# A change to a kernel

A Trainium2 kernel in raw Bass. Each change is traced through the code before it is run; then its result is given, and at the end why.

## The inputs

From the reference program:

~~~python
kernel_name = 'mk_decoder_postln_d2_seqx_r4_0ffa7b'
~~~

The reference program's inputs, by name, type and shape:

~~~text
x: float32 [4, 512, 512]
ctx_1024: float32 [4, 512, 256]
L0_attn_input_ln_w: float32 [512]
L0_attn_w_in: float32 [2048, 512]
L0_attn_conv_w: float32 [1024, 1, 4]
L0_attn_conv_b: float32 [1024]
L0_attn_w_x: float32 [160, 1024]
L0_attn_dt_ln_w: float32 [128]
L0_attn_b_ln_w: float32 [16]
L0_attn_c_ln_w: float32 [16]
L0_attn_w_dt: float32 [1024, 128]
L0_attn_b_dt: float32 [1024]
L0_attn_A_log: float32 [1024, 16]
L0_attn_D_skip: float32 [1024]
L0_attn_w_out: float32 [512, 1024]
L0_attn_pre_ff_ln_w: float32 [512]
L0_attn_w_gate: float32 [1408, 512]
L0_attn_w_up: float32 [1408, 512]
L0_attn_w_down: float32 [512, 1408]
L0_xattn_in_proj_w: float32 [512, 256]
L0_xattn_conv_w: float32 [512, 4]
L0_xattn_conv_b: float32 [512]
L0_xattn_x_proj_w: float32 [48, 512]
L0_xattn_dt_proj_w: float32 [512, 16]
L0_xattn_dt_proj_b: float32 [512]
L0_xattn_A_log: float32 [512, 16]
L0_xattn_D: float32 [512]
L0_ffn_gate_weight: float32 [8, 512]
L0_ffn_w_gate: float32 [8, 352, 512]
L0_ffn_w_up: float32 [8, 352, 512]
L0_ffn_w_down: float32 [8, 512, 352]
L0_ffn_sw_gate: float32 [704, 512]
L0_ffn_sw_up: float32 [704, 512]
L0_ffn_sw_down: float32 [512, 704]
L1_attn_w_norm: float32 [512]
L1_attn_w_qkv: float32 [512, 6144]
L1_attn_w_out: float32 [2048, 512]
L1_attn_pm: float32 [2, 32, 16, 64]
L1_xattn_Wq: float32 [128, 256]
L1_xattn_bq: float32 [128]
L1_xattn_Wk: float32 [128, 256]
L1_xattn_bk: float32 [128]
L1_ffn_router_weight: float32 [64, 512]
L1_ffn_router_bias: float32 [64]
L1_ffn_expert_bias: float32 [64, 512]
~~~

## The kernel

This version passes the check below. Parts that the changes do not touch are left out, as marked.

~~~python
import concourse.bass as bass
from concourse import mybir
from contextlib import ExitStack
P = 128
SEQS, TOK, HID = 4, 512, 512
KC = HID // P
TT = TOK // P
DI, NST, RANK, TAPS = 1024, 16, 128, 4
UC = DI // P
CTX, DIB, RANKB = 256, 512, 16
CC = CTX // P
ROWSB = 64
FF = 1408
FA = FF // P
EXP, FE, FS = 8, 352, 704
SHARED = -(-FS // P)
ROUTED = EXP * FE // P
FC = SHARED + ROUTED
MIXED = [c for c in range(ROUTED) if c * P // FE != (c * P + P - 1) // FE]
PASSES = [(0, 8), (8, 18), (18, FC)]
HIDMAX = FA
HEADS, DH, SEG = 32, 64, 4
FOLDS = HEADS * DH // P
EXR = 64
NSLOT, SLOT = 4, 1024
NHB = 3
BC = 2 * NST
HOP, SLACK, LOAD = 0.15, 0.4, 4.5
EPS, EPS_LN = 1e-6, 1e-5
EPS_SEG = 1.1920929e-07
NEG = -3.0e38
_PACK = [("in_ln", KC), ("pre_ln", KC), ("conv_bA", UC), ("conv_wA", UC * TAPS), ("dt_bA", UC),
# ... lines 33 to 37 left out
COL = {}
PACK = 0
# ... lines 40 to 42 left out
UNITS = 3 * SEQS
PER = {"h_mm": 20, "h_up": 12, "h_conv": 12, "h_u": 12, "h_th": 20, "h_gz": UC, "h_tr": 3, "h_sq": KC, "h_stat": KC,
       "h_xn": KC, "h_rstd": 3, "h_bsq": 2, "h_tstat": 1, "h_bstat": 1, "h_tn": 2, "h_bcf": 1, "h_bc": 4,
       "h_done": 3, "delta": 3, "hx_in": 16, "ctx_in": 16, "tctx_in": 16, "x_in": 16, "out_done": 16 * TT,
       "mm": KC, "x1": KC, "resid": 1, "xn": KC, "sq": 5, "stat": 1, "rstd": 8, "xe": 16, "bst": 10, "nrm": 4 * TT,
       "v": 4, "lv": 7, "vpart": 12, "down": 28, "gt": FA + FC, "gu": FA + FC, "th": FA + FC, "sg": FA + FC, "hid": FA + FC, "su": ROUTED,
       "cwb": ROUTED, "nat": 5, "gz": TT, "g1": TT, "g2": TT, "route": 2, "rt": 12, "ft": 9, "rexp": 1,
       "cw": 1, "cwt": 1, "cwr": 2, "qk": 2, "qk_sb": 2, "en": TT, "en_max": TT, "en_exp": TT, "en_t": TT, "att": TT,
       "en_rec": TT, "en_sc": TT, "score": 1, "sg_s": 5, "sg_p": 1, "seg_exp": 1, "att_t": 1, "att_sb": 1, "fexp": 1, "wm": 2,
       "wt_t": 1, "wt": 1, "xs": TT, "bn": 2, "y": TT, "res_t": 1}
def span(t, k):
    return (0, FA) if t == "ffn_down" else [x for x in PASSES if x[0] <= k < x[1]][0]
def plan():
    nodes = {}
    def put(rank, task, engine, us, *after):
        nodes[task, engine] = (rank, us, [a if len(a) == 3 else a + (0,) for a in after if a])
    def chain(rank, task, parts, *after):
        for engine, us in parts:
            put(rank, task, engine, us, *after)
            after = ((task, engine),)
        return after[0]
    for q in range(UNITS):
        b, first = q // 3, NST * q
        last = (("sb", first - 2, 0), "dve") if q else None
        ready = (("c_bc", b, 0), "dve") if q % 3 == 0 else (("p_bs", b, 0), "dve")
        for k in range(4):
            after = [(("dt_mm", q, k - 1), "act")] if k else [last, ready, (("sa", first - 2, 0), "act") if q else None]
            chain(15, ("dt_mm", q, k), [("pe", 0.9), ("act", 1.45)], *after)
        put(15, ("dt_exp", q, 0), "act", 3.2, (("dt_mm", q, 3), "act"))
        chain(15, ("dt_b", q, 0), [("dve", 1.45), ("act", 1.9)], (("dt_exp", q, 0), "act"),
              (("sb", first - 2, 0), "pool") if q else None)
        put(50, ("dt_c", q, 0), "dve", 9.2, (("dt_b", q, 0), "act"), (("sb", first - 1, 0), "dve") if q else None)
        put(40, ("dt_c", q, 0), "act", 2.8, (("dt_c", q, 0), "dve", -2.2))
        put(40, ("dt_c", q, 0), "pool", 0.2, (("dt_c", q, 0), "dve", -4.5))
        put(10, ("dt_c", q, 0), "pe", 0.3, (("dt_mm", q, 3), "act"), (("sb", first - 1, 0), "dve") if q else None)
        for n in range(first, first + NST):
            back = (("sb", n - 1, 0), "dve") if n > first else (("dt_c", q, 0), "dve")
            prev = (("sa", n - 1, 0), "dve") if n > first else back
            put(10, ("sa", n, 0), "pe", 0.65, back, (("dt_c", q, 0), "pe"))
            put(91, ("sa", n, 0), "dve", 4.45 + 2.3 * (n == first), back,
                (("sa", n - 1, 0), "act") if n > first else (("dt_c", q, 0), "act"),
                (("fin", q - 1, 0), "dve") if q and n == first else None)
            if n < first + NST - 1:
                put(40, ("sa", n, 0), "act", 2.85, prev)
            put(91, ("sb", n, 0), "dve", 4.55 if n < first + NST - 1 else 2.3, (("sa", n, 0), "dve"), (("sa", n, 0), "pe"),
                (("sb", n - 2, 0), "pool") if n - 2 >= first else None)
            put(40, ("sb", n, 0), "pool", 4.6, (("sa", n + 1, 0), "dve") if n < first + NST - 1 else (("sb", n, 0), "dve"))
        put(85, ("fin", q, 0), "dve", 5.3 if q % 3 else 3, (("sb", first + NST - 1, 0), "pool"),
            (("p_gz", b, 2 * UC - 1), "dve") if q % 3 else None)
    for b in range(SEQS):
        put(60, ("c_load", b, 0), "act", 0.1, (("p_mm", b - 1, 2 * UC - 1), "pe") if b >= 2 else
            (("c_mm", 0, 3), "pe") if b else None)
        for n in range(4):
            put(60, ("c_mm", b, n), "pe", 1.8, (("c_ev", b, n - 1), "dve") if n else (("c_load", b, 0), "act", 4),
                (("p_gz", b - 1, 2 * UC - 1), "dve") if b else None, (("gate", b - 2, 0), "dve") if b >= 2 else None)
            chain(60, ("c_ev", b, n), [("act", 0.75), ("dve", 2.6)], (("c_mm", b, n), "pe"))
            chain(60, ("c_th", b, n), [("act", 0.6), ("dve", 0.7)], (("c_ev", b, n), "dve"))
        chain(60, ("c_bc", b, 0), [("pe", 3.6), ("dve", 2.1)], (("c_th", b, 3), "dve"),
              (("sb", NST * (3 * b - 2) - 1, 0), "dve") if b else None)
        put(20, ("hx_load", b, 0), "act", 0.1, (("t_sq", b - 1, 0), "pool") if b else None,
            (("t_rs", b - 1, 0), "dve") if b else None)
        for k in range(KC):
            chain(20, ("p_sq", b, k), [("act", 0.6), ("pe", 0.9)], (("hx_load", b, 0), "act", 6),
# ... lines 106 to 155 left out
        def downs(kind, lo, hi, *after):
            for k in range(lo, hi):
                put(30, (kind + "_down", b, k), "pe", 3.6, ((kind + "_ev", b, hi - 1), "dve"),
                    ((kind + "_down", b, k - 1), "pe") if k > lo else None)
            put(30, (kind + "_down", b, k), "dve", 2.9, ((kind + "_down", b, k), "pe"), *after)
            return (kind + "_down", b, k), "dve"
        def norm(n, at, us):
            chain(30, ("ln", b, n), [("dve", us), ("act", 1.9)], at)
            chain(30, ("ln_y", b, n), [("dve", 2.8)], (("ln", b, n), "act"))
            if n:
                chain(30, ("ln_t", b, n), [("pe", 3.6), ("act", 2.4)], (("ln_y", b, n), "dve", -0.6))
            return ("ln_t" if n else "ln_y", b, n), "act" if n else "dve"
# ... lines 168 to 222 left out
def schedule():
# ... lines 224 to 227 left out
    for k, (_, _, after) in nodes.items():
        for t, e, _ in after:
            users.setdefault((t, e), []).append(k)
    ready = {"pe": [], "act": [], "dve": [], "pool": []}
    for k in nodes:
        if not left[k]:
# ... lines 234 to 237 left out
    def start(x):
        at, (task, engine) = x
        if engine == "pe" and lender(task) and len(lent) >= NSLOT:
            at = max(at, end.get((lent[-NSLOT], "pe"), 1e9) + LOAD)
        return max(at, free[engine])
    while any(ready.values()):
        best = {e: min(start(x) for x in r) for e, r in ready.items() if r}
        engine = min(best, key=lambda e: best[e])
        limit = best[engine] + SLACK
        pick = min((x for x in ready[engine] if start(x) <= limit), key=lambda x: (nodes[x[1]][0], spot[x[1]]))
        begin, k = start(pick), pick[1]
        ready[engine].remove(pick)
        if engine == "pe" and lender(k[0]):
            lent.append(lender(k[0]))
        end[k] = free[engine] = begin + nodes[k][1]
        order[engine].append(k[0])
        for u in users.get(k, ()):
            left[u] -= 1
            if not left[u]:
                ready[u[1]].append((max(end[t, e] + lag + HOP for t, e, lag in nodes[u][2]), u))
    return order
SIGNALS = (
    [f"slot{i}" for i in range(NSLOT)] + ["pk_in", "memz", "pm_in", "aneg", "set"] +
    ["x_in", "hx_in", "ctx_in", "tctx_in", "out_done"] +
    ["h_stat", "h_mm", "h_tr", "h_tstat", "h_bstat", "h_dtm", "b_row", "c_row",
     "h_sq", "h_ln", "h_rstd", "h_up", "h_th", "h_bsq", "dt_abs", "dt_exp", "dt_log", "da",
     "h_xn", "h_tap", "h_conv", "h_u", "h_gz", "h_tn", "h_bcf", "h_bc", "dt_one", "dt_res", "delta",
     "dbu", "scan", "hc", "h_y", "h_done", "firsts", "acc"] +
    ["mm", "gt", "gu", "fold", "folded", "down", "stat", "nat", "res_t", "route", "cwt", "cwb", "qk", "en", "en_t", "score",
     "att_t", "wt_t",
     "sq", "ln", "rstd", "th", "rexp", "qk_sb", "en_exp", "seg_exp", "att_sb", "fexp", "xs",
     "x1", "xn", "sg", "su", "hid", "v", "lv", "vpart", "xe", "bst", "nrm", "gz", "g1", "g2", "rt", "cw", "cwr", "en_max",
     "en_rec", "en_sc", "sg_s", "sg_p", "ft", "wm", "wt", "bn", "y", "resid", "att"])
def build(nc, pack, w_in, w_x, w_bc, w_dt, x_in_w, x_proj_w, x_dt_w, w_out, w_fgu, w_fdn, w_egu, w_edn,
          w_qk, ebias, w_qo, pm, xT, ctxT, out):
    f32, f32r, u32 = mybir.dt.float32, mybir.dt.float32r, mybir.dt.uint32
    ALU, ACT, AX = mybir.AluOpType, mybir.ActivationFunctionType, mybir.AxisListType
    with ExitStack() as ctx:
        def sb(name, shape, dt=f32):
            return ctx.enter_context(nc.sbuf_tensor(name, shape, dt))
        s = {n: ctx.enter_context(nc.semaphore(n)) for n in SIGNALS}
        every = range(min(x.num for x in s.values()), max(x.num for x in s.values()) + 1)
        ps = ctx.enter_context(nc.psum_tensor("ps", [P, 8, 512], f32))
        pk = sb("pk", [P, PACK])
        wseg = sb("wseg", [P, KC, P])
        pseg = sb("pseg", [P, HID])
        sel = sb("sel", [P, BC], f32r)
        selE = sb("selE", [64, ROUTED * 4], f32r)
        selM = sb("selM", [64, len(MIXED), P], f32r)
        eb = sb("eb", [EXR, HID])
        cwr = sb("cwr", [64, TOK], f32r)
# ... lines 289 to 291 left out
        yb2 = sb("yb", [P, 2, 4, TOK])
        dl = sb("dl", [P, 4, TOK])
        du = sb("du", [P, 4, TOK])
        ya = sb("ya", [P, 4, TOK])
        da = sb("da", [P, 2, 4 * TOK])
        hb = sb("hb", [P, NHB, 4 * TOK])
        hr_ = sb("hr", [P, TOK])
        tn = sb("tn", [P, TOK])
        bcf = sb("bcf", [BC, TOK])
        bct = sb("bct", [P, TOK], f32r)
        X = sb("X", [P, KC, TOK])
        V = sb("V", [P, KC, TOK])
        T1 = sb("T1", [P, KC, TOK])
        T2 = sb("T2", [P, KC, TOK])
        R = sb("R", [P, TOK])
        hid = sb("hid", [P, HIDMAX, TOK])
        sm = sb("sm", [P, 72])
        def c(name, i=0, n=1, parts=P):
            return pk[0:parts, COL[name] + i:COL[name] + i + n]
        def dav(i):
            return da[:, i, :].rearrange("p (c t) -> p c t", t=TOK)
        def hbv(i):
            return hb[:, i, :].rearrange("p (c t) -> p c t", t=TOK)
        ident, ones = c("ident", 0, P), c("ones", 0, P)
# ... lines 316 to 325 left out
        S = hid[:, 8, :]
        aT = hid[:, 9, :]
        th = T1[:, 0:2, :]
        def yb(b):
            return yb2[:, b % 2]
        def cx(b):
            return hid[:, 0:CC, :] if b < 2 else V[:, 0:CC, :]
        def htc(b):
            return hid[:, 2:4, :] if b < 2 else V[:, 2:4, :]
        at = {"sm": 0, "hid": 0}
        def small(n, home="sm"):
            at[home] += n
            return (sm if home == "sm" else hid[:, 10, :])[:, at[home] - n:at[home]]
        def small3(e, home="sm"):
            return small(TT * e, home).rearrange("p (t e) -> p t e", e=e)
# ... lines 341 to 353 left out
        def wide(ap, n):
            return ap.unsqueeze(1).to_broadcast([ap.shape[0], n, ap.shape[-1]])
# ... lines 356 to 358 left out
        def of(name, b, v):
            return s[name], PER[name] * b + v
# ... lines 361 to 402 left out
        with nc.Block(no_gpsimd_drain=True) as block:
# ... lines 404 to 427 left out
            def _(pe):
                used = [0]
                def slot():
                    k = used[0]
                    used[0] += 1
                    pe.wait_ge(s[f"slot{k % NSLOT}"], 16 * (k // NSLOT + 1))
                    return ring[:, k % NSLOT, :]
                cur = {}
                def down(b, k, lo, hi, done):
                    if (k - lo) % 2 == 0:
                        cur["down"] = slot()
                    base = (k - lo) % 2 * HID
                    pe.wait_ge(*of("hid", b, done + hi - lo))
                    for e in range(TT):
                        i = pe.matmul(ps[:, e, :], hid[:, k - lo, e * P:(e + 1) * P], cur["down"][:, base:base + HID],
                                      start=(k == lo), stop=(k == hi - 1 and done > 0))
                        if k == hi - 1:
                            i.then_inc(s["down"], 1)
                    if (k - lo) % 2 == 1 and k < hi - 1:
                        i.then_inc(s["fold"], 1)
                def brow(n):
                    u, m = divmod(n, NST)
                    se, bc = (selr, bcr) if u % 3 else (selx, bcx)
                    pe.matmul(ps[:, 5, :], se[:, m:m + 1].to_broadcast([2 * BC, P]), bc, start=True, stop=True)\
                        .then_inc(s["b_row"], 1)
                for t, b, n in order["pe"]:
                    if t == "p_sq":
                        if n == 0:
                            pe.wait_ge(*of("h_bc", b, 2))
                        pe.wait_ge(*of("h_sq", b, n + 1))
                        pe.matmul(ps[:, 6, :], ones, ht[:, n % 2, :], start=(n == 0), stop=(n == KC - 1))\
                            .then_inc(s["h_stat"], 1)
                    elif t == "p_mm":
# ... lines 461 to 466 left out
                        if 2 <= n < UC:
                            pe.wait_ge(*of("h_conv", b, 4 + n - 1))
                        elif n == UC:
                            pe.wait_ge(*of("h_bcf", b, 1))
                        elif n == UC + 1:
                            pe.wait_ge(*of("h_rstd", b, 3))
                        elif n >= 2 + UC:
                            pe.wait_ge(*of("h_gz", b, n - 1 - UC))
                        for k in range(KC):
                            if n == 0:
                                pe.wait_ge(*of("h_xn", b, k + 1))
                            o = (n % 2) * KC * P + k * P
                            i = pe.matmul(ps[:, 4 + 2 * (n % 2), :], cur["w"][:, o:o + P], hx[:, k, :],
                                          start=(k == 0), stop=(k == KC - 1))
                        i.then_inc(s["h_mm"], 1)
                    elif t == "p_bc":
                        if n == 0:
                            cur["x"] = slot()
                            pe.wait_ge(*of("h_u", b, 4 + UC))
                        for k in range(4 * n, 4 * n + 4):
                            i = pe.matmul(ps[:, 4, :], cur["x"][:, k * P:(k + 1) * P], ucv[:, k, :],
# ... lines 488 to 493 left out
                    elif t == "p_bb":
                        if n == 0:
                            cur["x"] = slot()
                            pe.wait_ge(*of("h_tn", b, 2))
                        for k in range(4 * n, 4 * n + 4):
                            i = pe.matmul(ps[0:BC, 4, :], cur["x"][:, k * BC:(k + 1) * BC], ucv[:, k, :],
# ... lines 500 to 507 left out
                    elif t == "c_mm":
                        if n == 0:
                            cur["c"] = slot()
                            pe.wait_ge(*of("ctx_in", b, 16))
                            if b:
                                pe.wait_ge(*of("h_gz", b - 1, UC))
                        else:
                            pe.wait_ge(*of("h_conv", b, n))
                        for k in range(CC):
                            o = (n * CC + k) * P
# ... lines 518 to 520 left out
                    elif t == "c_bc":
                        w = slot()
                        pe.wait_ge(*of("h_conv", b, 4))
                        for k in range(4):
                            pe.wait_ge(*of("h_u", b, k + 1))
                            i = pe.matmul(ps[0:ROWSB, 6, :], w[:, k * ROWSB:(k + 1) * ROWSB], yb(b)[:, k, :],
                                          start=(k == 0), stop=(k == 3))
                        i.then_inc(s["h_tr"], 1)
                    elif t == "dt_mm":
                        q, a = b, b % 3 - 1
                        if n == 0:
                            cur["d"] = slot()
                            if a >= 0:
                                pe.wait_ge(*of("h_tn", q // 3, 2))
                            else:
                                pe.wait_ge(*of("h_bc", q // 3, 2))
                            if q:
                                pe.wait_ge(s["dbu"], NST * q)
# ... lines 539 to 543 left out
                    elif t == "dt_c":
                        pe.wait_ge(s["dt_abs"], 4 * b + 4)
                        if b % 3 == 1:
                            pe.wait_ge(*of("h_bc", b // 3, 4))
                        brow(NST * b)
                    elif t == "sa":
# ... lines 550 to 557 left out
                    elif t == "fold":
                        w = slot()
                        if n == 0:
                            pe.wait_ge(s["set"], 1)
                            pe.wait_ge(*of("h_gz", 0, UC))
                        for m in range(KC):
                            pe.matmul(ps[:, m, 8 * n:8 * n + 8], w[:, m * P:(m + 1) * P],
# ... lines 565 to 651 left out
                    elif t == "route_a":
                        pe.wait_ge(*of("xe", b, 4))
                        if b + 1 < SEQS:
                            pe.wait_ge(*of("h_gz", b + 1, UC))
                        for e in range(TT):
                            for k in range(KC):
# ... lines 658 to 665 left out
                    elif t == "att_qk":
                        w = slot()
                        pe.wait_ge(*of("tctx_in", b, 16))
                        if b + 1 < SEQS:
                            pe.wait_ge(*of("h_gz", b + 1, UC))
                        if b + 2 < SEQS:
                            pe.wait_ge(*of("h_bc", b + 2, 2))
                        for g in range(2):
                            if g:
# ... lines 675 to 735 left out
            def _(act):
                cnt = {"ln": 0, "h_ln": 0}
                def rstd(dst, src, key, eps, parts=P, scale=1.0):
                    pre = "h_" if key == "h" else ""
                    n = cnt[pre + "ln"] = cnt[pre + "ln"] + 1
                    act.preload_act_table_set("natural_log_exp_and_others")
                    act.activation(dst, src, ACT.Ln, bias=c("eps", eps, 1, parts), scale=scale).then_inc(s[pre + "ln"], 1)
                    act.wait_ge(s[pre + "ln"], n)
                    act.activation(dst, dst, ACT.Exp, scale=-0.5).then_inc(s[pre + "rstd"], 1)
                def exps(n):
                    u, m = divmod(n, NST)
                    for k in range(4):
                        i = act.activation(dav(n % 2)[:, k, 1:], dl[:, k, 1:], ACT.Exp,
                                           scale=Aneg[:, (4 * (u % 3 - 1) if u % 3 else UC) + k, m:m + 1])
                    i.then_inc(s["da"], 1)
                act.dma_start(X[:, :, :], xT[0]).then_inc(s["x_in"], 16)
                act.wait_ge(s["memz"], 4)
# ... lines 753 to 762 left out
                for t, b, n in order["act"]:
# ... lines 764 to 774 left out
                    elif t == "t_load":
                        if b + 2 < SEQS:
                            act.wait_ge(*of("h_bc", b + 2, 2))
                        elif b + 1 < SEQS:
                            act.wait_ge(*of("h_mm", b + 1, 20))
# ... lines 780 to 794 left out
                    elif t in ("p_ev", "c_ev"):
# ... lines 796 to 801 left out
                        else:
                            if n == 0 and b >= 2:
                                act.wait_ge(*of("g2", b - 2, TT))
                            dst, bank, w, bias = yb(b)[:, n, :], 6, "conv_wB", "conv_bB"
                        act.activation(dst, ps[:, bank, :], ACT.Identity, bias=c(bias, n),
                                       scale=c(w, n * TAPS + 3)).then_inc(s["h_up"], 1)
                    elif t in ("p_th", "c_th"):
                        k = n + 4 * (t == "p_th")
                        act.wait_ge(*of("h_conv", b, k + 1))
                        if n >= 2:
                            act.wait_ge(*of("h_u", b, k - 1))
                        src, dst = (ucv[:, n, :], ht) if t == "p_th" else (yb(b)[:, n, :], htc(b))
                        act.activation(dst[:, n % 2, :], src, ACT.Tanh).then_inc(s["h_th"], 1)
# ... lines 815 to 824 left out
                    elif t == "p_bt":
                        act.wait_ge(*of("h_tstat", b, 1))
                        rstd(hr, ps[:, 6, :], "h", 0, scale=float(HID) / RANK)
                    elif t == "p_bb" and n:
                        act.wait_ge(*of("h_tr", b, 3))
                        act.wait_ge(s["h_dtm"], 12 * b + 4)
                        act.activation(bcf[:, :], ps[0:BC, 4, :], ACT.Square).then_inc(s["h_bsq"], 1)
                    elif t == "p_bs":
                        act.wait_ge(*of("h_bstat", b, 1))
                        rstd(hr[0:BC], ps[0:BC, 6, :], "h", 0, parts=BC)
                    elif t == "dt_mm":
                        q, a = b, b % 3 - 1
                        if q and n == 0:
                            act.wait_ge(s["acc"], NST * q - 2)
                            act.wait_ge(s["da"], NST * q)
                        bias = c("dt_bA", 4 * a + n) if a >= 0 else c("dt_bB", n)
                        act.wait_ge(s["h_dtm"], 4 * q + n + 1)
                        act.activation(dl[:, n, :], ps[:, 5, :], ACT.Relu, bias=bias)
                        act.activation(hbv(1)[:, n, :], ps[:, 5, :], ACT.Abs, bias=bias).then_inc(s["dt_abs"], 1)
                    elif t == "dt_exp":
                        act.preload_act_table_set("natural_log_exp_and_others")
                        act.wait_ge(s["dt_abs"], 4 * b + 4)
                        act.activation(hb[:, 1, :], hb[:, 1, :], ACT.Exp, scale=-1.0).then_inc(s["dt_exp"], 1)
                    elif t == "dt_b":
                        act.wait_ge(s["dt_one"], b + 1)
                        if b:
                            act.wait_ge(s["scan"], NST * b - 1)
                        act.preload_act_table_set("natural_log_exp_and_others")
                        act.activation(da[:, 0, :], hb[:, 2, :], ACT.Ln).then_inc(s["dt_log"], 1)
                    elif t == "dt_c":
                        act.wait_ge(s["dt_res"], 3 * b + 3)
                        act.wait_ge(s["firsts"], b + 1)
                        exps(NST * b)
                    elif t == "sa":
                        if b % NST < NST - 1:
                            if b:
                                act.wait_ge(s["scan"], b)
                            exps(b + 1)
                    elif t == "t_sq":
                        for k in range(KC):
                            act.wait_ge(*of("x1", b, k + 1))
                            act.activation(T1[:, k, :], V[:, k, :], ACT.Square).then_inc(s["sq"], 1)
                    elif t == "t_rs":
                        act.wait_ge(*of("stat", b, 1))
                        rstd(R[:, :], ps[:, 0, :], "t", 0)
                    elif t in ("ffn_ev", "exp_ev"):
                        f = n if t == "ffn_ev" else FA + n
                        act.wait_ge(*of("gt", b, f + 1))
                        if f >= 2:
                            act.wait_ge(*of("hid", b, f - 1))
                        act.activation(th[:, f % 2, :], ps[:, 2 * (n % 2), :], ACT.Tanh, scale=0.5)\
                            .then_inc(s["th"], 1)
                    elif t == "ln":
                        act.wait_ge(*of("bst", b, 2 * n + 2))
                        rstd(r4, mv[:, :, 1], "t", 1)
# ... lines 880 to 883 left out
                    elif t == "gate":
                        if b + 1 < SEQS:
                            act.wait_ge(*of("h_u", b + 1, 4 + UC))
                        for e in range(TT):
                            act.wait_ge(*of("v", b, e + 1))
# ... lines 889 to 892 left out
                    elif t == "att_qk":
                        for g, (dst, bias) in enumerate(((qT, "bq"), (kT, "bk"))):
                            act.wait_ge(*of("qk", b, g + 1))
                            act.activation(dst, ps[:, 6, :], ACT.Identity, bias=c(bias)).then_inc(s["qk_sb"], 1)
                    elif t == "att_row":
                        act.wait_ge(*of("en_max", b, n + 1))
# ... lines 899 to 934 left out
            def _(dve):
                def spread(b, n, src):
                    for e in range(TT):
                        i = dve.bn_stats(bn[:, e, :], src[:, e, :])
                    i.then_inc(s["bst"], 1)
                    dve.wait_ge(*of("bst", b, 2 * n + 1))
                    for e in range(TT):
                        i = dve.bn_aggr(mv[:, e, :], bn[:, e, :])
                    i.then_inc(s["bst"], 1)
                def grow(b, base):
                    for e in range(TT):
                        dve.wait_ge(*of("down", b, base + e + 1))
                        dve.tensor_tensor(nat[:, e, :], ps[:, e, :], nat[:, e, :], ALU.add).then_inc(s["vpart"], 1)
                S3 = S.rearrange("p (t h j) -> p t h j", h=HEADS, j=SEG)
                Sj = S.rearrange("p (h j) -> p h j", j=SEG)
                mb = smx[:, :].unsqueeze(2).to_broadcast([P, P, SEG])
                steps = {"rt": 0, "ft": 0, "h_tap": 0}
                def stage(name, i):
                    steps[name] += 1
                    i.then_inc(s[name], 1)
                    dve.wait_ge(s[name], steps[name])
                def step(i):
                    stage("rt", i)
                def fstep(i):
                    stage("ft", i)
                def conv(b, k, n, bank, dst, w):
                    dve.wait_ge(*of("h_up", b, k + 1))
                    for tap in (2, 1, 0):
                        lag = 3 - tap
                        i = dve.scalar_tensor_tensor(out=dst[:, lag:], in0=ps[:, bank, 0:TOK - lag],
                                                     scalar=c(w, n * TAPS + tap), in1=dst[:, lag:],
                                                     op0=ALU.mult, op1=ALU.add)
                        if tap:
                            stage("h_tap", i)
                        else:
                            i.then_inc(s["h_conv"], 1)
                def silu(b, k, h, u):
                    dve.wait_ge(*of("h_th", b, k + 1))
                    dve.scalar_tensor_tensor(out=u, in0=h, scalar=1.0, in1=u, op0=ALU.add, op1=ALU.mult)\
                        .then_inc(s["h_u"], 1)
                def dbu(n):
                    m = n % NST
                    dve.wait_ge(s["b_row"], n + 1)
                    if m >= NHB:
                        dve.wait_ge(s["acc"], n - NHB + 1)
                    dve.tensor_tensor(hbv(m % NHB), du[:, :, :], wide(ps[:, 5, :], 4), ALU.mult).then_inc(s["dbu"], 1)
                dve.wait_ge(s["pk_in"], 32)
                dve.wait_ge(s["aneg"], 2)
# ... lines 983 to 995 left out
                for t, b, n in order["dve"]:
                    if t == "p_nrm":
                        dve.wait_ge(*of("h_rstd", b, 1))
                        for k in range(KC):
                            dve.scalar_tensor_tensor(out=hx[:, k, :], in0=hx[:, k, :], scalar=c("in_ln", k),
                                                     in1=hr, op0=ALU.mult, op1=ALU.mult).then_inc(s["h_xn"], 1)
                    elif t == "p_ev":
                        conv(b, 4 + n, n, 4 + 2 * (n % 2), ucv[:, n, :], "conv_wA")
# ... lines 1004 to 1009 left out
                    elif t == "p_gz":
                        g = n - UC
                        dve.wait_ge(*of("h_th", b, 4 + n + 1))
                        dve.scalar_tensor_tensor(out=yg[:, g, :], in0=yg[:, g, :], scalar=1.0,
                                                 in1=ps[:, 4 + 2 * (n % 2), :], op0=ALU.add, op1=ALU.mult)\
                            .then_inc(s["h_gz"], 1)
                    elif t == "p_bt":
                        dve.wait_ge(*of("h_rstd", b, 2))
                        dve.scalar_tensor_tensor(out=tn[:, :], in0=ps[:, 4, :], scalar=c("dt_ln"), in1=hr,
                                                 op0=ALU.mult, op1=ALU.mult).then_inc(s["h_tn"], 1)
                    elif t == "p_bs":
                        dve.wait_ge(*of("h_rstd", b, 3))
                        dve.scalar_tensor_tensor(out=bcf[:, :], in0=ps[0:BC, 4, :], scalar=c("bc_ln", 0, 1, BC),
                                                 in1=hr[0:BC], op0=ALU.mult, op1=ALU.mult).then_inc(s["h_bcf"], 1)
                        dve.wait_ge(*of("h_bcf", b, 1))
                        dve.tensor_copy(bcr[0:BC, :], bcf[:, :]).then_inc(s["h_bc"], 1)
                        dve.wait_ge(*of("h_bc", b, 3))
                        dve.tensor_tensor(bcr[BC:2 * BC, :], bcf[:, :], bcr[0:BC, :].bitcast(f32), ALU.subtract)\
                            .then_inc(s["h_bc"], 1)
                    elif t == "c_bc":
                        dve.wait_ge(*of("h_tr", b, 1))
                        dve.tensor_copy(tnx, ps[0:RANKB, 6, :]).then_inc(s["h_tn"], 1)
                        dve.tensor_copy(bcx[0:BC, :], ps[BC:2 * BC, 6, :]).then_inc(s["h_bc"], 1)
                        dve.wait_ge(*of("h_bc", b, 1))
                        dve.tensor_tensor(bcx[BC:2 * BC, :], ps[BC:2 * BC, 6, :], bcx[0:BC, :].bitcast(f32), ALU.subtract)\
                            .then_inc(s["h_bc"], 1)
                    elif t == "dt_b":
                        dve.wait_ge(s["dt_exp"], b + 1)
                        if b:
                            dve.wait_ge(s["acc"], NST * b - 1)
                        dve.tensor_scalar(hb[:, 2, :], hb[:, 1, :], 1.0, None, ALU.add).then_inc(s["dt_one"], 1)
                    elif t == "dt_c":
                        dve.wait_ge(s["dt_log"], b + 1)
                        dve.scalar_tensor_tensor(out=hb[:, 2, :], in0=hb[:, 2, :], scalar=-1.0, in1=hb[:, 1, :],
                                                 op0=ALU.add, op1=ALU.subtract).then_inc(s["dt_res"], 1)
                        dlf = dl[:, :, :].rearrange("p c t -> p (c t)")
                        dve.wait_ge(s["dt_res"], 3 * b + 1)
                        dve.tensor_tensor(hb[:, 2, :], da[:, 0, :], hb[:, 2, :], ALU.subtract).then_inc(s["dt_res"], 1)
                        dve.wait_ge(s["dt_res"], 3 * b + 2)
                        dve.tensor_tensor(dlf, dlf, hb[:, 2, :], ALU.add).then_inc(s["dt_res"], 1)
                        dve.wait_ge(s["dt_res"], 3 * b + 3)
                        a = b % 3 - 1
                        uu = ucv[:, 4 * a:4 * a + 4, :] if a >= 0 else yb(b // 3)
                        dve.tensor_tensor(du[:, :, :], dl[:, :, :], uu, ALU.mult).then_inc(s["delta"], 1)
                    elif t == "sa":
                        if b % NST == 0:
                            dve.wait_ge(s["delta"], b // NST + 1)
                            dbu(b)
                        h = b % NST % NHB
                        dve.wait_ge(s["da"], b + 1)
                        dve.wait_ge(s["dbu"], b + 1)
                        dve.tensor_tensor_scan(hb[:, h, :], da[:, b % 2, :], hb[:, h, :], 0.0, ALU.mult, ALU.add)\
                            .then_inc(s["scan"], 1)
                    elif t == "sb":
                        if b % NST < NST - 1:
                            dbu(b + 1)
                        h = b % NST % NHB
                        dve.wait_ge(s["c_row"], b + 1)
                        dve.wait_ge(s["scan"], b + 1)
                        dve.tensor_tensor(hbv(h), hbv(h), wide(ps[:, 7, :], 4), ALU.mult).then_inc(s["hc"], 1)
                    elif t == "fin":
                        dve.wait_ge(s["acc"], NST * (b + 1))
                        a = b % 3 - 1
                        y = yb(b // 3)
                        for k in range(4):
                            i = dve.scalar_tensor_tensor(out=ya[:, k, :] if a >= 0 else y[:, k, :],
                                                         in0=ucv[:, 4 * a + k, :] if a >= 0 else y[:, k, :],
                                                         scalar=c("DA", 4 * a + k) if a >= 0 else c("DB", k),
                                                         in1=ya[:, k, :], op0=ALU.mult, op1=ALU.add)
                        if a < 0:
                            i.then_inc(s["h_done"], 1)
# ... lines 1081 to 1092 left out
                    elif t == "x1":
# ... lines 1094 to 1097 left out
                        dve.wait_ge(*of("mm", b, n + 1))
                        dve.tensor_tensor(V[:, n, :], ps[:, n, :], X[:, n, :], ALU.add).then_inc(s["x1"], 1)
                    elif t == "t_rs":
                        dve.wait_ge(*of("rstd", b, 1))
# ... lines 1102 to 1106 left out
                    elif t in ("ffn_ev", "exp_ev"):
# ... lines 1108 to 1111 left out
                        dve.scalar_tensor_tensor(out=th[:, f % 2, :], in0=th[:, f % 2, :], scalar=1.0,
                                                 in1=ps[:, b0, :], op0=ALU.add, op1=ALU.mult).then_inc(s["sg"], 1)
                        dve.wait_ge(*of("sg", b, f + 1))
                        dve.wait_ge(*of("gu", b, f + 1))
# ... lines 1116 to 1149 left out
                    elif t == "ln_y":
                        dve.wait_ge(*of("rstd", b, (2, 3, 4, 6, 7)[n]))
                        for e in range(TT):
                            dve.tensor_scalar(nat[:, e, :], (nat if n else ps)[:, e, :], mv[:, e, 0:1], r4[:, e:e + 1],
                                              ALU.subtract, ALU.mult).then_inc(s["nrm" if n else "v"], 1)
                    elif t == "gate":
                        dve.wait_ge(s["h_done"], 3 * b + 1)
                        for e in range(TT):
                            dve.wait_ge(*of("gz", b, e + 1))
                            dve.scalar_tensor_tensor(out=T1[:, e, :], in0=T1[:, e, :], scalar=1.0, in1=nat[:, e, :],
                                                     op0=ALU.add, op1=ALU.mult).then_inc(s["g1"], 1)
                            dve.wait_ge(*of("g1", b, e + 1))
                            dve.scalar_tensor_tensor(out=T1[:, e, :], in0=T1[:, e, :], scalar=0.5, in1=yb(b)[:, e, :],
# ... lines 1163 to 1170 left out
                    elif t == "route_b":
# ... lines 1172 to 1191 left out
                        step(i)
                        dve.tensor_tensor(rc[:, :, :], ra[:, :, :], rb[:, :, :], ALU.add).then_inc(s["cw"], 1)
                    elif t == "route_c":
                        dve.wait_ge(*of("cwt", b, 1))
                        dve.tensor_copy(cwr[0:EXP, :], ps[0:EXP, 4, :]).then_inc(s["cwr"], 1)
                        dve.wait_ge(*of("cwr", b, 1))
                        dve.tensor_tensor(cwr[32:32 + EXP, :], ps[0:EXP, 4, :], cwr[0:EXP, :].bitcast(f32),
                                          ALU.subtract).then_inc(s["cwr"], 1)
                    elif t == "att_row":
                        dve.wait_ge(*of("en", b, n + 1))
# ... lines 1202 to 1208 left out
                    elif t == "seg_s":
# ... lines 1210 to 1218 left out
                        dve.wait_ge(*of("sg_s", b, 2))
                        dve.tensor_tensor(Sj, Sj, mb, ALU.subtract).then_inc(s["sg_s"], 1)
                    elif t == "seg_e":
                        dve.wait_ge(*of("seg_exp", b, 1))
                        dve.tensor_reduce(smx[:, :], Sj, AX.X, ALU.add).then_inc(s["sg_s"], 1)
                        dve.wait_ge(*of("sg_s", b, 4))
                        dve.reciprocal(smx[:, :], smx[:, :]).then_inc(s["sg_s"], 1)
# ... lines 1226 to 1232 left out
                    elif t == "xmix":
                        dve.wait_ge(*of("down", b, 20 + n + 1))
                        dve.tensor_tensor(nat[:, n, :], ps[:, n, :], nat[:, n, :], ALU.add).then_inc(s["lv"], 1)
                    elif t == "bias_a":
                        pf = ps[:, 0, 0:TT * EXR].rearrange("p (t e) -> p t e", e=EXR)
# ... lines 1238 to 1243 left out
                    elif t == "bias_b":
                        dve.wait_ge(*of("fexp", b, 1))
                        fstep(dve.tensor_reduce(rs, fl[:, :, :], AX.X, ALU.add))
                        fstep(dve.reciprocal(rs, rs))
                        fstep(dve.tensor_tensor(fl[:, :, :], fl[:, :, :], rs.unsqueeze(2).to_broadcast([P, TT, EXR]), ALU.mult))
# ... lines 1249 to 1253 left out
                        fstep(i)
                        dve.tensor_tensor(fw[:, :, :], fl[:, :, :], fr[:, :, :], ALU.subtract).then_inc(s["wm"], 1)
                        fstep(dve.tensor_reduce(rs, rm[:, :, :], AX.X, ALU.add))
                        dve.tensor_scalar(rs, rs, 1.0, None, ALU.add).then_inc(s["wm"], 1)
                    elif t == "bias_c":
                        dve.wait_ge(*of("wt_t", b, 1))
                        dve.tensor_copy(wT, ps[0:EXR, 0, :]).then_inc(s["wt"], 1)
                    elif t == "bias_d":
                        for e in range(TT):
                            dve.wait_ge(*of("down", b, 24 + e + 1))
                            i = dve.tensor_tensor(T1[:, e, :], ps[:, 1 + e, :], T1[:, e, :], ALU.add)
                        i.then_inc(s["lv"], 1)
                        dve.wait_ge(*of("lv", b, 7))
                        for e in range(TT):
                            i = dve.bn_stats(bn[:, e, :], T1[:, e, :])
                        i.then_inc(s["bn"], 1)
                        dve.wait_ge(*of("bn", b, 1))
                        for e in range(TT):
                            i = dve.bn_aggr(mv[:, e, :], bn[:, e, :])
                        i.then_inc(s["bn"], 1)
                    elif t == "bias_y":
                        dve.wait_ge(*of("rstd", b, 8))
                        for e in range(TT):
                            dve.tensor_scalar(ynat[:, e, :], T1[:, e, :], mv[:, e, 0:1], r4[:, e:e + 1],
                                              ALU.subtract, ALU.mult).then_inc(s["y"], 1)
            @block.gpsimd
            def _(pool):
                pool.memset(BDk[:, :, :], 0.0).then_inc(s["memz"], 1)
                pool.memset(BDn[:, :, :], 0.0).then_inc(s["memz"], 1)
                pool.memset(BDv[:, :, :], 0.0).then_inc(s["memz"], 1)
                pool.memset(cwr[:, :].bitcast(u32), 0).then_inc(s["memz"], 1)
                for t, b, n in order["pool"]:
                    if t == "t_sq":
                        pool.wait_ge(*of("x1", b, KC))
                        pool.tensor_tensor(X[:, :, :], X[:, :, :], V[:, :, :], ALU.add).then_inc(s["resid"], 1)
                    elif t == "dt_c":
                        pool.wait_ge(s["dt_res"], 3 * b + 2)
                        pool.memset(da[:, :, :].rearrange("p i (c t) -> p (i c) t", t=TOK)[:, :, 0:1], 0.0)\
                            .then_inc(s["firsts"], 1)
                    elif t == "sb":
                        u, m = divmod(b, NST)
                        pool.wait_ge(s["hc"], b + 1)
                        if m < NST - 1:
                            pool.wait_ge(s["scan"], b + 2)
                        if m == 0:
                            if u:
                                pool.wait_ge(s["h_done"], u)
                            pool.tensor_copy(ya[:, :, :], hbv(m % NHB)).then_inc(s["acc"], 1)
                        else:
                            pool.wait_ge(s["acc"], b)
                            pool.tensor_tensor(ya[:, :, :], ya[:, :, :], hbv(m % NHB), ALU.add).then_inc(s["acc"], 1)
        nc.all_engine_barrier(sems_to_clear=every)
def kernel(**inputs):
    import numpy as np
    import concourse.bacc as _bacc
    from concourse import mybir as _mybir
    from concourse.bass_utils import run_bass_kernel_spmd as _run
    g = {k: np.asarray(v) for k, v in inputs.items()}
    f = np.float32
    def cols(v, n):
        v = v.reshape((n, P) + v.shape[1:])
        return np.moveaxis(v, 0, 1).reshape(P, -1)
    def tiles(w, mc, kc):
        return np.ascontiguousarray(w.reshape(mc, P, kc, P).transpose(0, 3, 2, 1)).reshape(mc, P, kc * P)
    pack = np.zeros((P, PACK), f)
    def put(name, v):
        v = v.reshape(v.shape[0], -1)
        pack[:v.shape[0], COL[name]:COL[name] + v.shape[1]] = v
    A, B, M, D, E, F = "L0_attn_", "L0_xattn_", "L0_ffn_", "L1_attn_", "L1_xattn_", "L1_ffn_"
# ... lines 1323 to 1384 left out
    for name, a in arrays.items():
        a = np.ascontiguousarray(a)
        feeds["in_" + name] = a
        args.append(nc.dram_tensor("in_" + name, a.shape, _mybir.dt.from_np(a.dtype), kind="ExternalInput").ap())
    args.append(nc.dram_tensor("out", (SEQS, TOK, HID), _mybir.dt.float32, kind="ExternalOutput").ap())
# ... lines 1390 to 1393 left out
~~~

## The check

Each version is built for the chip and then run in the instruction-level simulator with its race detector on. The run must end, and the outputs must be finite and agree with the reference within bounds. A version can fail by a data race, a semaphore race, a deadlock, NaN or inf, wrong values, a read of memory that it has not written, or a refusal by the build. The simulator fills memory that was never written with NaN and refuses most reads of bytes that still belong to an earlier tile.

## Change 1, to the kernel above

~~~diff
--- before.py
+++ after.py
@@ -69,16 +69,16 @@
             after = [(("dt_mm", q, k - 1), "act")] if k else [last, ready, (("sa", first - 2, 0), "act") if q else None]
             chain(15, ("dt_mm", q, k), [("pe", 0.9), ("act", 1.45)], *after)
         put(15, ("dt_exp", q, 0), "act", 3.2, (("dt_mm", q, 3), "act"))
-        chain(15, ("dt_b", q, 0), [("dve", 1.45), ("act", 1.9)], (("dt_exp", q, 0), "act"),
-              (("sb", first - 2, 0), "pool") if q else None)
-        put(50, ("dt_c", q, 0), "dve", 9.2, (("dt_b", q, 0), "act"), (("sb", first - 1, 0), "dve") if q else None)
+        put(15, ("dt_b", q, 0), "act", 3.9, (("dt_exp", q, 0), "act"), (("sb", first - 2, 0), "pool") if q else None)
+        put(15, ("dt_b", q, 0), "pool", 4.6, (("dt_exp", q, 0), "act"))
+        put(50, ("dt_c", q, 0), "dve", 6.9, (("dt_b", q, 0), "act"), (("dt_b", q, 0), "pool", -2.2), (("sb", first - 1, 0), "dve") if q else None)
         put(40, ("dt_c", q, 0), "act", 2.8, (("dt_c", q, 0), "dve", -2.2))
         put(40, ("dt_c", q, 0), "pool", 0.2, (("dt_c", q, 0), "dve", -4.5))
         put(10, ("dt_c", q, 0), "pe", 0.3, (("dt_mm", q, 3), "act"), (("sb", first - 1, 0), "dve") if q else None)
         for n in range(first, first + NST):
             back = (("sb", n - 1, 0), "dve") if n > first else (("dt_c", q, 0), "dve")
             prev = (("sa", n - 1, 0), "dve") if n > first else back
-            put(10, ("sa", n, 0), "pe", 0.65, back, (("dt_c", q, 0), "pe"))
+            put(10, ("sa", n, 0), "pe", 0.65, back, (("dt_c", q, 0), "pe"), (("sa", n, 0), "dve", -4.4) if n == first else None)
             put(91, ("sa", n, 0), "dve", 4.45 + 2.3 * (n == first), back,
                 (("sa", n - 1, 0), "act") if n > first else (("dt_c", q, 0), "act"),
                 (("fin", q - 1, 0), "dve") if q and n == first else None)
@@ -261,7 +261,7 @@
     ["x_in", "hx_in", "ctx_in", "tctx_in", "out_done"] +
     ["h_stat", "h_mm", "h_tr", "h_tstat", "h_bstat", "h_dtm", "b_row", "c_row",
      "h_sq", "h_ln", "h_rstd", "h_up", "h_th", "h_bsq", "dt_abs", "dt_exp", "dt_log", "da",
-     "h_xn", "h_tap", "h_conv", "h_u", "h_gz", "h_tn", "h_bcf", "h_bc", "dt_one", "dt_res", "delta",
+     "h_xn", "h_tap", "h_conv", "h_u", "h_gz", "h_tn", "h_bcf", "h_bc", "dt_one", "dt_sum", "dt_res", "delta",
      "dbu", "scan", "hc", "h_y", "h_done", "firsts", "acc"] +
     ["mm", "gt", "gu", "fold", "folded", "down", "stat", "nat", "res_t", "route", "cwt", "cwb", "qk", "en", "en_t", "score",
      "att_t", "wt_t",
@@ -846,13 +846,16 @@
                         act.wait_ge(s["dt_abs"], 4 * b + 4)
                         act.activation(hb[:, 1, :], hb[:, 1, :], ACT.Exp, scale=-1.0).then_inc(s["dt_exp"], 1)
                     elif t == "dt_b":
-                        act.wait_ge(s["dt_one"], b + 1)
+                        act.wait_ge(s["dt_exp"], b + 1)
                         if b:
+                            act.wait_ge(s["acc"], NST * b - 1)
                             act.wait_ge(s["scan"], NST * b - 1)
                         act.preload_act_table_set("natural_log_exp_and_others")
+                        act.activation(hb[:, 2, :], hb[:, 1, :], ACT.Identity, bias=1.0).then_inc(s["dt_one"], 1)
+                        act.wait_ge(s["dt_one"], b + 1)
                         act.activation(da[:, 0, :], hb[:, 2, :], ACT.Ln).then_inc(s["dt_log"], 1)
                     elif t == "dt_c":
-                        act.wait_ge(s["dt_res"], 3 * b + 3)
+                        act.wait_ge(s["dt_res"], 2 * b + 2)
                         act.wait_ge(s["firsts"], b + 1)
                         exps(NST * b)
                     elif t == "sa":
@@ -1033,21 +1036,15 @@
                         dve.wait_ge(*of("h_bc", b, 1))
                         dve.tensor_tensor(bcx[BC:2 * BC, :], ps[BC:2 * BC, 6, :], bcx[0:BC, :].bitcast(f32), ALU.subtract)\
                             .then_inc(s["h_bc"], 1)
-                    elif t == "dt_b":
-                        dve.wait_ge(s["dt_exp"], b + 1)
-                        if b:
-                            dve.wait_ge(s["acc"], NST * b - 1)
-                        dve.tensor_scalar(hb[:, 2, :], hb[:, 1, :], 1.0, None, ALU.add).then_inc(s["dt_one"], 1)
                     elif t == "dt_c":
                         dve.wait_ge(s["dt_log"], b + 1)
-                        dve.scalar_tensor_tensor(out=hb[:, 2, :], in0=hb[:, 2, :], scalar=-1.0, in1=hb[:, 1, :],
+                        dve.scalar_tensor_tensor(out=hb[:, 2, :], in0=hb[:, 2, :], scalar=-1.0, in1=da[:, 0, :],
                                                  op0=ALU.add, op1=ALU.subtract).then_inc(s["dt_res"], 1)
                         dlf = dl[:, :, :].rearrange("p c t -> p (c t)")
-                        dve.wait_ge(s["dt_res"], 3 * b + 1)
-                        dve.tensor_tensor(hb[:, 2, :], da[:, 0, :], hb[:, 2, :], ALU.subtract).then_inc(s["dt_res"], 1)
-                        dve.wait_ge(s["dt_res"], 3 * b + 2)
-                        dve.tensor_tensor(dlf, dlf, hb[:, 2, :], ALU.add).then_inc(s["dt_res"], 1)
-                        dve.wait_ge(s["dt_res"], 3 * b + 3)
+                        dve.wait_ge(s["dt_res"], 2 * b + 1)
+                        dve.wait_ge(s["dt_sum"], b + 1)
+                        dve.tensor_tensor(dlf, dlf, hb[:, 2, :], ALU.subtract).then_inc(s["dt_res"], 1)
+                        dve.wait_ge(s["dt_res"], 2 * b + 2)
                         a = b % 3 - 1
                         uu = ucv[:, 4 * a:4 * a + 4, :] if a >= 0 else yb(b // 3)
                         dve.tensor_tensor(du[:, :, :], dl[:, :, :], uu, ALU.mult).then_inc(s["delta"], 1)
@@ -1286,8 +1283,11 @@
                     if t == "t_sq":
                         pool.wait_ge(*of("x1", b, KC))
                         pool.tensor_tensor(X[:, :, :], X[:, :, :], V[:, :, :], ALU.add).then_inc(s["resid"], 1)
+                    elif t == "dt_b":
+                        pool.wait_ge(s["dt_exp"], b + 1)
+                        pool.tensor_tensor(dl[:, :, :], dl[:, :, :], hbv(1), ALU.add).then_inc(s["dt_sum"], 1)
                     elif t == "dt_c":
-                        pool.wait_ge(s["dt_res"], 3 * b + 2)
+                        pool.wait_ge(s["dt_res"], 2 * b + 1)
                         pool.memset(da[:, :, :].rearrange("p i (c t) -> p (i c) t", t=TOK)[:, :, 0:1], 0.0)\
                             .then_inc(s["firsts"], 1)
                     elif t == "sb":
~~~

### Trace

1. The diff in order.
- `plan()`: DVE `dt_b` is dropped, ACT `dt_b` becomes 3.9 us, a Pool `dt_b` appears, DVE `dt_c` gains a dependence on it, and PE `sa` for n == first gains a dependence on DVE `sa`.
- `SIGNALS`: `dt_sum` is added.
- ACT `dt_b`: Identity from `hb[:,1]` to `hb[:,2]` with bias 1.0, then Ln; it now waits on `dt_exp` and `acc`.
- ACT `dt_c`: its wait becomes `dt_res` 2b+2.
- DVE: the `dt_b` branch is removed and `dt_c` has two `dt_res` steps, touching hb slot 2, `da[:,0]` and `dl`.
- Pool: new `dt_b` (`dl += hbv(1)`); `dt_c` waits for `dt_res` 2b+1.

2. Values. Let e = exp(-|x|) in hb slot 1, w = 1+e in slot 2, L = ln w in `da[:,0]`. Before: dl = relu + (L - ((w-1) - e)). After: slot 2 = (w-1) - L, Pool makes dl = relu + e, and DVE subtracts: relu + e - (w-1) + L. These are algebraically equal. For e = 1e-9, w rounds to 1, L = 0, and the result is relu + 1e-9, so the small tail survives. For e = 1, w-1-L = 0.307 and relu + 1 - 0.307 = relu + 0.693. Rounding differs only at the fp32 level.

3. Is the Identity legal? `act.activation(hb[:, 2, :], hb[:, 1, :], ACT.Identity, bias=1.0)` reads and writes SBUF f32 on ScalarE. The Trainium skill's ScalarE page gives func(scale*in + bias), with an immediate or pointer bias and one rounding, and lists identity as filler in every table set, so the preloaded Ln/Exp set serves it. How the builder materialises a float bias of 1.0 is not printed; `eps` goes through the pack, which leaves a small open risk. 1.0 is an ordinary constant.

4. Slot 2 before the Identity. Its previous user in unit q-1 is m = 14 (14 % 3 = 2), n = 16q-2, whose last reader is Pool `sb`, bringing `acc` to 16q-1. ACT now has `act.wait_ge(s["acc"], NST * b - 1)`: 15 for q = 1, 31 for q = 2, 175 for q = 11. This is the removed DVE wait, moved with the write. The Ln target `da[:,0]` is covered by `scan` >= 16b-1: scan 16b-2, the last even one, is done. Inside ACT, `dt_one` >= b+1 separates Identity from Ln, and ACT alone increments it now, once a unit.

5. Slot 1 and `dl` under the new Pool add. It waits `dt_exp` >= b+1. That increment follows the ACT wait `dt_abs` >= 4b+4, so the four Abs have completed. ScalarE is strict FIFO, and each Relu into `dl` stands before its Abs on that engine; the former in-place DVE add reached `dl` through the same chain. Exp has completed by its own increment. Identity reading slot 1 alongside Pool is read against read.

6. Who overwrites slot 1 after the Pool read? `dbu(16q+1)` on DVE, issued in `sb` 16q after `dt_c`. DVE `dt_c` contains `dve.wait_ge(s["dt_sum"], b + 1)`, so the Pool read is complete. The same wait orders Pool's write of `dl` before DVE's subtraction. ACT's read of slot 1 is behind `dt_log`, which DVE also waits for.

7. Did the removed DVE `dt_b` protect anything else? Its `acc` wait could have covered slot 0 for `dbu(16q)`, which has no `acc` wait at m = 0. The slot's last reader is Pool `sb` 16q-1. DVE `fin` q-1 waits `acc` >= 16q, and `sa` first depends on `fin` q-1, so DVE order covers it.

8. Counts of `dt_res`. Two per unit: after unit 0 it is 2, after unit 11 it is 24. The DVE waits 2b+1 and 2b+2 follow their own increments. Pool's memset at 2b+1 touches column 0 of `da` slots 0 and 1. Does an unfinished reader remain? The first step is now the only DVE reader of `da[:,0]` here, so 2b+1 suffices; the second reads `dl` and slot 2. `da[:,1]` was last read by scan 16q-1, whose completion DVE waited for in `sb` 16q-1, ahead of `dt_c`. ACT `exps(16b)` needs 2b+2 and `firsts`, so both the final `dl` and the free `da[:,0]` are covered. The du product follows 2b+2. No stale constant 3 remains on a printed line.

9. Queue order and deadlock. A pick is made only after its predecessors, so a wait is safe if its producer is an ancestor. ACT `dt_b` waits `acc` 16q-1: ancestor Pool `sb` 16q-2 is listed. Pool `dt_b` waits `dt_exp`: listed. DVE `dt_c` waits for ACT and Pool `dt_b`: listed. Pool `dt_c` comes after DVE `dt_c`, hence after Pool `dt_b`.

10. A hidden ring? ACT `dt_mm` waits `acc` >= 16q-2, meaning Pool `sb` 16q-3, yet its ancestors give only DVE `sb` 16q-2 and thus Pool `sb` 16q-4. If Pool `dt_b` (rank 15) were queued ahead of Pool `sb` 16q-3 (rank 40), Pool would wait on `dt_exp` while ACT waited on Pool. `sb` 16q-3 is ready at the end of DVE `sa` 16q-2. `dt_b` is ready only after DVE `sb` 16q-2 (4.55), four `dt_mm` (about 9.4) and `dt_exp` (3.2): some 17 us later. Pool has finished `sb` 16q-4 before that DVE `sb` starts, leaving a possible `t_sq` as the competitor. `sb` 16q-3 is therefore taken first by a wide margin. Pool `dt_b` ahead of `sb` 16q-2 is harmless, since `dt_exp` does not need it.

11. The PE edge: PE `sa` first follows DVE `sa` first. That DVE task waits `b_row` 16q+1, from PE `dt_c`, which is already an earlier PE predecessor, and no printed DVE `sa` wait needs PE `sa`. Only DVE `sb` does. No cycle. The bodies of `sa` on PE and of the start of `schedule` are left out; the verdict does not lean on them.

12. Remaining. `dt_sum` is created from `SIGNALS` and lies in the cleared range; roughly a hundred semaphores are under the 256 on the core, of which some are reserved. Pool's operands are both SBUF [P,4,512] f32, so the no-PSUM rule holds. The skill's warning about consecutive Pool instructions concerns other cores' partitions; these adds keep each core on its own.

13. Weighing: the riskiest new access is Pool's in-place `dl` add with its slot 1 read, closed by DVE's `dt_sum` wait. The open points are the float bias and Pool placement, both leaning safe. The forecast is a pass.

Verdict before the run: it passes the check (chance of passing: 87 in 100).

### Result

The version passed the check. It also gave the right result on a Trainium2 chip.

## Why change 1 passed

A near version deadlocked:

~~~text
DeadlockException: Deadlock detected!
simulate(): machine quiescent with 14 timeline(s) still parked — deadlock:
  Core 0: PE waits for DVE, DVE waits for PE.
  Core 0: PE is stuck at I-2084 (Matmult, kernel.py:451): dbu (Sem144) is 80 and must be >= 81. DVE I-10227 (TensorTensor, kernel.py:983) would add 1, but comes 4 instructions after I-10220, where DVE is stuck; 111 more instructions would add to it.
  Core 0: DVE is stuck at I-10220 (TensorTensor, kernel.py:1123): cwb (Sem162) is 9 and must be >= 10. PE I-2088 (Matmult, kernel.py:627) would add 1, but comes 2 instructions after I-2084, where PE is stuck; 78 more instructions would add to it.
[cut]
~~~

From that version to this one:

~~~diff
--- before.py
+++ after.py
@@ -79,5 +79,5 @@
             back = (("sb", n - 1, 0), "dve") if n > first else (("dt_c", q, 0), "dve")
             prev = (("sa", n - 1, 0), "dve") if n > first else back
-            put(10, ("sa", n, 0), "pe", 0.65, back, (("dt_c", q, 0), "pe"))
+            put(10, ("sa", n, 0), "pe", 0.65, back, (("dt_c", q, 0), "pe"), (("sa", n, 0), "dve", -4.4) if n == first else None)
             put(91, ("sa", n, 0), "dve", 4.45 + 2.3 * (n == first), back,
                 (("sa", n - 1, 0), "act") if n > first else (("dt_c", q, 0), "act"),
~~~

The result rests most on queue order. `dbu(16q)` is issued inside DVE's first `sa` of a unit. PE's first `sa` must wait for it before its next `brow`; that body is left out, but the message shows the wait.

In the near version PE's first `sa` of a unit needed only DVE `dt_c` and PE `dt_c`, at rank 10. DVE's first `sa` needed DVE `dt_c`, ACT `dt_c` and `fin`, so DVE could queue other work first. The message shows this at 80 = 16·5, the first `sa` of unit 5. PE is stuck at a Matmult, with `dbu` at 80 of 81; line 451 is the matmul in `brow`, and by the count it is `brow(81)`. The DVE TensorTensor that would raise it comes after one needing `cwb` 10, whose PE Matmult is two instructions behind the stuck one.

The edge `(("sa", n, 0), "dve", -4.4) if n == first else None` closes this. `schedule()` releases a task only after its predecessors are picked, so PE `sa` is queued after DVE `sa`. Work ahead of DVE `sa` already has its listed PE producers queued. The lag only shifts modelled time. This rule comes from the code.

The kernel before the change lacked the edge too; likely only its modelled times kept the order safe.

The trace in hindsight. The forecast was right. No step about values, counts or buffer reuse proved false. Step 9 states the deciding rule, "a wait is safe if its producer is an ancestor", but never applies it to PE's wait on `dbu`. Step 11 tests the new edge only as a possible cause of a cycle and finds "No cycle"; it misses that the edge removes one. The pass is therefore only partly explained, and step 13 names the `dl` add as riskiest. Step 11 says of the left-out bodies that "the verdict does not lean on them", which is wrong: PE's `sa` body holds the `dbu` wait that makes the queue order matter. Step 10 rested on modelled times, and step 3 on a guess about the float bias. The check settles the bias and Pool placement for the simulator, and the separate chip run gave the right result.

To carry over. When a change alters modelled times or edges in a list-scheduled kernel, check for each cross-engine wait that the task issuing the increment is an ancestor of the waiting task, including an increment issued inside another engine's task, as `dbu` is in DVE's first `sa`.
